# A change to a kernel

A Trainium2 kernel in raw Bass. Each change is traced through the code before it is run; then its result is given, and at the end why.

## The reference

~~~python
import numpy as np
import jax
import jax.numpy as jnp
def _softmax(x, axis=-1):
    return jax.nn.softmax(x, axis=axis)
def _gelu(x):
    return jax.nn.gelu(x, approximate=True)
def _silu(x):
    return jax.nn.silu(x)
def _sigmoid(x):
    return jax.nn.sigmoid(x)
def _layernorm(x, axis=-1, eps=1e-05):
    m = jnp.mean(x, axis=axis, keepdims=True)
    v = jnp.var(x, axis=axis, keepdims=True)
    return (x - m) / jnp.sqrt(v + eps)
def _scatter_add(tgt, idx, src, axis=0):
    return tgt.at[idx].add(src)
def _segment_sum(src, seg, n):
    return jax.ops.segment_sum(src, seg, n)
kernel_name = 'mk_adj_ffn_d1_adj_r2_51ba83'
def setup_inputs(seed: int=0):
    np.random.seed(seed)
    _w = jnp.asarray
    def _rec_inputs():
        import jax
        import jax.numpy as jnp
        _gk = jax.random.key(seed)
        x = -8.776e-05 + 1 * jax.random.normal(jax.random.fold_in(_gk, 1), (10000, 128), jnp.float32)
        _w = (1.0 + jnp.arange(10000, dtype=jnp.float32)) ** (-0.5)
        _w = _w / _w.mean()
        _pij = jnp.clip(0.0004 * _w[:, None] * _w[None, :], 0.0, 1.0)
        _a = jax.random.uniform(jax.random.fold_in(_gk, 2), (10000, 10000)) < _pij
        _a = jnp.logical_or(_a, jnp.eye(10000, dtype=bool))
        _af = _a.astype(jnp.float32)
        _af = _af * jax.random.uniform(jax.random.fold_in(_gk, 3), (10000, 10000), jnp.float32, 0.05, 1)
        adj = _af
        return (x, adj)
    x, adj = _rec_inputs()
    def _L0_gnn_setup():
        import jax, jax.numpy as jnp
        import numpy as np
        N_USER = 10000
        N_ITEM = 10000
        HID = 128
        key = jax.random.key(seed)
        k1, k2, k3, k4, k5, k6, k7 = jax.random.split(key, 7)
        scale = 1.0 / np.sqrt(HID)
        return {'user_feat': jax.random.normal(k1, (N_USER, HID), dtype=jnp.float32), 'item_feat': jax.random.normal(k2, (N_ITEM, HID), dtype=jnp.float32), 'adj': jax.random.uniform(k3, (N_USER, N_ITEM), dtype=jnp.float32), 'W_item': jax.random.uniform(k4, (HID, HID), dtype=jnp.float32, minval=-scale, maxval=scale), 'b_item': jax.random.uniform(k5, (HID,), dtype=jnp.float32, minval=-scale, maxval=scale), 'W_user': jax.random.uniform(k6, (HID, HID), dtype=jnp.float32, minval=-scale, maxval=scale), 'b_user': jax.random.uniform(k7, (HID,), dtype=jnp.float32, minval=-scale, maxval=scale)}
    _L0_gnn_all = _L0_gnn_setup()
    _L0_gnn_in = {k: v for k, v in _L0_gnn_all.items() if k in ('item_feat', 'W_item', 'b_item', 'W_user', 'b_user')}
    del _L0_gnn_all
    def _L0_ffn_setup():
        import jax, jax.numpy as jnp
        import numpy as np
        B, T, D, H, E = (16, 2048, 128, 256, 8)
        key = jax.random.key(seed)
        ks = jax.random.split(key, 5)
        x = jax.random.normal(ks[0], (B, T, D), dtype=jnp.float32)
        gate_w = jax.random.normal(ks[1], (D, E), dtype=jnp.float32) * 0.02
        gate_b = jnp.zeros((E,), dtype=jnp.float32)
        W1 = jax.random.normal(ks[2], (E, D, H), dtype=jnp.float32) * 0.02
        b1 = jnp.zeros((E, H), dtype=jnp.float32)
        W2 = jax.random.normal(ks[3], (E, H, D), dtype=jnp.float32) * 0.02
        b2 = jnp.zeros((E, D), dtype=jnp.float32)
        return {'x': x, 'gate_w': gate_w, 'gate_b': gate_b, 'W1': W1, 'b1': b1, 'W2': W2, 'b2': b2}
    _L0_ffn_all = _L0_ffn_setup()
    _L0_ffn_in = {k: v for k, v in _L0_ffn_all.items() if k in ('gate_w', 'gate_b', 'W1', 'b1', 'W2', 'b2')}
    del _L0_ffn_all
    return {'x': x, 'adj': adj, 'L0_gnn_item_feat': _L0_gnn_in['item_feat'], 'L0_gnn_W_item': _L0_gnn_in['W_item'], 'L0_gnn_b_item': _L0_gnn_in['b_item'], 'L0_gnn_W_user': _L0_gnn_in['W_user'], 'L0_gnn_b_user': _L0_gnn_in['b_user'], 'L0_ffn_gate_w': _L0_ffn_in['gate_w'], 'L0_ffn_gate_b': _L0_ffn_in['gate_b'], 'L0_ffn_W1': _L0_ffn_in['W1'], 'L0_ffn_b1': _L0_ffn_in['b1'], 'L0_ffn_W2': _L0_ffn_in['W2'], 'L0_ffn_b2': _L0_ffn_in['b2']}
def reference(x, adj, L0_gnn_item_feat, L0_gnn_W_item, L0_gnn_b_item, L0_gnn_W_user, L0_gnn_b_user, L0_ffn_gate_w, L0_ffn_gate_b, L0_ffn_W1, L0_ffn_b1, L0_ffn_W2, L0_ffn_b2):
    import jax
    import jax.numpy as jnp
    def _L0_gnn_ref(user_feat, item_feat, adj, W_item, b_item, W_user, b_user):
        import jax, jax.numpy as jnp
        import numpy as np
        N_USER = 10000
        N_ITEM = 10000
        HID = 128
        h = item_feat @ W_item.T + b_item
        b = user_feat @ W_user.T + b_user
        return jax.nn.relu(adj @ h + b)
    def _L0_ffn_ref(x, gate_w, gate_b, W1, b1, W2, b2):
        import jax, jax.numpy as jnp
        import numpy as np
        B, T, D, H, E = (16, 2048, 128, 256, 8)
        Bb, Tt, Dd = x.shape
        Ee = gate_w.shape[1]
        xf = x.reshape(-1, Dd)
        N = xf.shape[0]
        logits = xf @ gate_w + gate_b
        probs = jax.nn.softmax(logits, axis=-1)
        top2_vals, top2_idx = jax.lax.top_k(probs, 2)
        cw = jnp.zeros((N, Ee), dtype=xf.dtype).at[jnp.arange(N)[:, None], top2_idx].add(top2_vals)
        def step(acc, params):
            w1, bb1, w2, bb2, we = params
            h = jax.nn.gelu(xf @ w1 + bb1, approximate=False)
            y = h @ w2 + bb2
            return (acc + we[:, None] * y, None)
        out, _ = jax.lax.scan(step, jnp.zeros_like(xf), (W1, b1, W2, b2, cw.T))
        return out.reshape(Bb, Tt, Dd)
    x = x + _L0_gnn_ref(_layernorm(x, axis=-1), L0_gnn_item_feat, adj, L0_gnn_W_item, L0_gnn_b_item, L0_gnn_W_user, L0_gnn_b_user)
    x = x + _L0_ffn_ref(_layernorm(x, axis=-1)[None], L0_ffn_gate_w, L0_ffn_gate_b, L0_ffn_W1, L0_ffn_b1, L0_ffn_W2, L0_ffn_b2)[0]
    return x
_drawn_inputs = setup_inputs
def setup_inputs(seed=0):
    import zlib
    import numpy as np
    out = dict(_drawn_inputs(seed))
    spreads = {'L0_ffn_gate_b': (0.0, 0.578), 'L0_ffn_b1': (0.0, 0.8), 'L0_ffn_b2': (0.0, 0.435)}
    factors = {'L0_ffn_gate_w': 3.306, 'L0_ffn_W1': 7.752, 'L0_ffn_W2': 7.053}
    for name, (base, spread) in spreads.items():
        noise = np.random.default_rng([zlib.crc32(name.encode()), seed]).standard_normal(out[name].shape)
        drawn = base * np.exp(spread * noise) if base else spread * noise
        out[name] = jnp.asarray(drawn.astype(out[name].dtype))
    for name, factor in factors.items():
        out[name] = (out[name] * factor).astype(out[name].dtype)
    return out
~~~

## The kernel

This version passes the check below. Parts that the changes do not touch are left out, as marked.

~~~python
import concourse.bass as bass
from concourse import mybir
from contextlib import ExitStack
import numpy as np
P = 128
N = 10000
D = 128
E = 8
H = 256
HH = H // P
T = 500
NB = N // T
Q = 4
TQ = T // Q
KT = N // P
KREM = N - KT * P
CT = 2
NC = KT // CT
NPOS = NC + 1
LINE = 1024
RAW = 8
SPL = 4
GT = 3
GD = GT * D
NG = KT // GT
NPAIR = NG // 2
ISLOTS = 5
HBANKS = 4
EPS = 1e-5
LO_ROW = 32
GS = 12
assert NC * CT == KT and NG * GT == KT and NPAIR * 2 == NG
assert NPOS % RAW == 0 and NPOS % SPL == 0
AT_CW = D
AT_TOKEN = D + E
RW = 140
CAP = N + T
SPARE = E * CAP
WW = 2 * H
NBIAS = 4
PER = 2
FIRST = 6
EARLY = 3
LOOPED = PER * (NB - FIRST)
NLATE = LOOPED + EARLY
def full(units):
    return E * (units * TQ - 1) + 1
for _i in range(FIRST, NB + 1):
    for _s in range(PER if _i < NB else EARLY):
        assert 2 * T * (_i - 1) - T * (PER * (_i - FIRST) + _s) >= full(Q)
def late_blocks(waiting):
    found = []
    for units in (Q, 2, 1):
        while waiting >= full(units):
            found.append(units)
            waiting -= units * TQ
    return found + [1] * (E + (waiting - E) // TQ)
LATE = late_blocks(2 * N - T * NLATE)
BLOCKS = NLATE + len(LATE)
def groups_by(p):
    return min(NG + 1, 2 * p // GT + HBANKS) if p >= 0 else 0
def groups_at(p):
    return range(groups_by(p - 1), groups_by(p))
HLAG = 3
def groups_split_at(p):
    return groups_at(0) if p == 0 else groups_at(p - HLAG) if p > HLAG else ()
W_SPLIT = 14
T_TURN, T_BACK, T_GATE, T_PREFIX = 2, 8, 12, 23
U_TURN, U_DENSE = 35, 38
A_RELU, A_STORE, A_NORM, A_EXP, A_USER = 2, 9, 11, 16, 38
V_X1, V_NORM, V_LOGITS, V_PROB, V_COMPARE, V_RANK, V_MASK, V_DEST = 5, 8, 15, 17, 18, 20, 21, 26
V_USTATS, V_UNORM = 14, 32
S_ROWS = 11
APART = 12
S_LOAD = 8
B_TURN, B_UP, B_DOWN, B_ROWS = 8, 13, 19, 25
B_HI, B_GELU, B_GHI, B_KEEP = 11, 16, 17, 23
B_PICK, B_LO, B_META, B_GLO, B_SCALE = 0, 11, 12, 17, 27
def in_pass(i, s):
    return lambda per, back, more=0: i * (PER * per) + (per * (s - PER * FIRST - back) + more)
def numbered(n):
    return lambda per, back, more=0: per * (n - back) + more
def units(n):
    return LATE[n - NLATE] if n >= NLATE else Q
def wide(u):
    return u * TQ + u * TQ % 2
def units_before(n):
    return Q * min(n, NLATE) + sum(LATE[0:max(0, n - NLATE)])
def reuse(n):
    return 1 if n <= NLATE else 2
def slot(n):
    return n % 2 if n < NLATE else n % 4
def slot_reuse(n):
    return 2 if n <= NLATE + 1 else 4
def w_slot(n):
    return n % 2 if n < NLATE else (n - NLATE + 1) % 3
def w_reuse(n):
    return 2 if n <= NLATE else 3
assert NLATE % 2 == 1 and slot(NLATE) == 3 and w_slot(NLATE) == 1
def since(engine, done, value):
    if not (isinstance(value, int) and value <= 0):
        engine.wait_ge(done, value)
def build(nc, adj_main, adj_rem, xR, itemT, item_rem, w_itemT, b_item, w_userT, b_user, gate_w,
          gate_b_rows, w_rows, bias, ident, before, tri, pick, book, tokens, filling, out):
    fp32 = mybir.dt.float32
    fp32r = mybir.dt.float32r
    i32 = mybir.dt.int32
    u32 = mybir.dt.uint32
    ALU = mybir.AluOpType
    ACT = mybir.ActivationFunctionType
    AX = mybir.AxisListType
    lists = nc.dram_tensor("lists", (E * CAP + T, RW), fp32).ap()
    out_tiles = out.rearrange("(n q p) d -> n p q d", q=Q, p=TQ)
    with ExitStack() as ctx:
        def sb(name, shape, dt=fp32):
            return ctx.enter_context(nc.sbuf_tensor(name, shape, dt))
        def bank(name):
            return ctx.enter_context(nc.psum_tensor(name, [P, 512], fp32))
        def sem(name):
            return ctx.enter_context(nc.semaphore(name))
        h_hi = sb("h_hi", [P, (KT + 1) * D], fp32r)
        h_lo = sb("h_lo", [P, (KT + 1) * D], fp32r)
        with ExitStack() as whole:
            raw = [whole.enter_context(nc.sbuf_tensor(f"raw{s}", [P, CT * T], fp32)) for s in range(RAW)]
        a_lo = [sb(f"a_lo{s}", [P, CT * T], fp32r) for s in range(RAW)]
        a_hi = [sb(f"a_hi{s}", [P, CT * T], fp32r) for s in range(SPL)]
        w_item_sb = sb("w_item_sb", [P, D])
        w_user_sb = sb("w_user_sb", [P, D])
        b_user_sb = sb("b_user_sb", [P, 1])
        gate_w_sb = sb("gate_w_sb", [P, E])
        gate_b_sb = sb("gate_b_sb", [P, Q * E])
        w_table = sb("w_table", [P, 2, E * WW], fp32r)
        bias_sb = sb("bias_sb", [P, E * NBIAS])
        ident_sb = sb("ident_sb", [P, P])
        before_sb = sb("before_sb", [P, E * E])
        tri_sb = sb("tri_sb", [P, 2 * P])
        power_sb = sb("power_sb", [TQ, Q])
        r_sb = sb("r_sb", [P, 512])
        xn_sb = sb("xn_sb", [P, T])
        xr_sb = sb("xr_sb", [P, Q * D])
        x1_sb = sb("x1_sb", [P, Q * D])
        rows_sb = sb("rows_sb", [P, Q * RW])
        stats_sb = [sb(f"stats_sb{n}", [TQ, Q * 6]) for n in range(2)]
        mv_sb = [sb(f"mv_sb{n}", [TQ, Q * 2]) for n in range(2)]
        var_sb = [sb(f"var_sb{n}", [TQ, Q]) for n in range(2)]
        rstd_sb = [sb(f"rstd_sb{n}", [TQ, Q]) for n in range(2)]
        logit_sb = sb("logit_sb", [TQ, Q * E])
        top_sb = sb("top_sb", [TQ, Q])
        shift_sb = sb("shift_sb", [TQ, Q * E])
        exp_sb = sb("exp_sb", [TQ, Q * E])
        sum_sb = sb("sum_sb", [TQ, Q])
        inv_sb = sb("inv_sb", [TQ, Q])
        prob_sb = sb("prob_sb", [TQ, Q * E])
        rank_sb = sb("rank_sb", [TQ, Q * E])
        mask_sb = sb("mask_sb", [TQ, (Q + 1) * E])
        dest_sb = sb("dest_sb", [TQ, Q * E])
        dest_at = sb("dest_at", [TQ, 2 * Q], u32)
        book_sb = sb("book_sb", [TQ, 2 * E + 2 * (E + 1)])
        key_sb = sb("key_sb", [TQ, E + 1])
        best_sb = sb("best_sb", [TQ, 1])
        both_sb = sb("both_sb", [TQ, 2 * (E + 1)])
        picked = [sb(f"picked{s}", [TQ, 2], i32) for s in range(4)]
        one_hot = [sb(f"one_hot{s}", [TQ, E + 1]) for s in range(4)]
        taken_sb = sb("taken_sb", [TQ, E])
        ends_at = sb("ends_at", [TQ, E], i32)
        cw_all = sb("cw_all", [TQ, Q * E])
        cw_sb = [sb(f"cw_sb{s}", [TQ, Q]) for s in range(4)]
        tok_at = [sb(f"tok_at{s}", [TQ, Q], u32) for s in range(4)]
        b_block = [sb(f"b_block{s}", [P, NBIAS]) for s in range(3)]
        w_block = [sb(f"w_block{s}", [P, 2, WW], fp32r) for s in range(2)]
        with ExitStack() as first_pass:
            bias_rows = first_pass.enter_context(nc.sbuf_tensor("bias_rows", [P, GD], fp32r))
            pick_sb = first_pass.enter_context(nc.sbuf_tensor("pick_sb", [P, P], fp32r))
        xg_sb = sb("xg_sb", [P, Q * RW])
        g_sb = [sb(f"g_sb{j}", [P, 512]) for j in range(HH)]
        with ExitStack() as first_pass:
            items = [first_pass.enter_context(nc.sbuf_tensor(f"items{s}", [P, 2 * GD], fp32)) for s in range(ISLOTS)]
        xb_hi = sb("xb_hi", [P, T], fp32r)
        xb_lo = sb("xb_lo", [P, T], fp32r)
        g_hi = [sb(f"g_hi{j}", [P, T], fp32r) for j in range(HH)]
        g_lo = [sb(f"g_lo{j}", [P, T], fp32r) for j in range(HH)]
        y_sb = sb("y_sb", [P, T])
        yr_sb = sb("yr_sb", [P, Q * D])
        gt_sb = r_sb[0:TQ, 0:Q * E * E]
        eq_sb = r_sb[0:TQ, Q * E * E:2 * Q * E * E]
        sel_sb = r_sb[0:TQ, 0:2 * Q * E]
        halves = lambda t: [t[:, 0:T], t[:, T:2 * T]]
        works = [dict(rows=xg_sb, hi=xb_hi, lo=xb_lo, g=g_sb, g_hi=g_hi, g_lo=g_lo, y=y_sb),
                 dict(rows=raw[0], hi=a_hi[0], lo=a_lo[4], g=halves(raw[1]), g_hi=halves(a_hi[1]), g_lo=halves(a_lo[5]), y=raw[2])]
        added_rows = [yr_sb, raw[3], raw[6], raw[7]]
        experts = [(w_block[s][:, 0, :], w_block[s][:, 1, :]) for s in range(2)] + [(a_hi[2][:, 0:WW], a_hi[3][:, 0:WW])]
        def work(n):
            return works[0] if n <= NLATE else works[(n - NLATE) % 2]
        def yr_slot(n):
            return 0 if n < NLATE else (n - NLATE + 1) % 4
        def yr_reuse(n):
            return 1 if n < NLATE else 4
        acc = bank("acc")
        ps_x = bank("ps_x")
        ps_v = bank("ps_v")
        ps_g = bank("ps_g")
        ps_b = bank("ps_b")
        ps_z = [bank(f"ps_z{j}") for j in range(HH)]
        ps_y = bank("ps_y")
        ps_h = [ps_v, ps_g, ps_b, ps_z[0]]
        w_item_landed = sem("w_item_landed")
        b_item_landed = sem("b_item_landed")
        pick_landed = sem("pick_landed")
        const_landed = sem("const_landed")
        filled = sem("filled")
        item_landed = [sem(f"item_landed{s}") for s in range(ISLOTS)]
        bias_hi_ready = sem("bias_hi_ready")
        bias_ready = sem("bias_ready")
        h_product = sem("h_product")
        h_hi_ready = sem("h_hi_ready")
        h_ready = sem("h_ready")
        w_landed = [sem(f"w_landed{n}") for n in range(E // 2)]
        w_hi_ready = sem("w_hi_ready")
        w_ready = sem("w_ready")
        power_ready = sem("power_ready")
        raw_landed = [sem(f"raw_landed{s}") for s in range(RAW)]
        hi_ready = sem("hi_ready")
        lo_ready = sem("lo_ready")
        adj_used = sem("adj_used")
        xr_landed = sem("xr_landed")
        u_stats = sem("u_stats")
        u_moments = sem("u_moments")
        u_var = sem("u_var")
        u_rstd = sem("u_rstd")
        u_normed = sem("u_normed")
        u_turned = sem("u_turned")
        u_kept = sem("u_kept")
        u_dense = sem("u_dense")
        relu_ready = sem("relu_ready")
        x1_ready = sem("x1_ready")
        x1_stored = sem("x1_stored")
        t_turned = sem("t_turned")
        t_stats = sem("t_stats")
        t_moments = sem("t_moments")
        var_clear = sem("var_clear")
        t_var = sem("t_var")
        t_rstd = sem("t_rstd")
        t_normed = sem("t_normed")
        t_back = sem("t_back")
        xn_ready = sem("xn_ready")
        logits_done = sem("logits_done")
        gate_step = sem("gate_step")
        shift_ready = sem("shift_ready")
        exp_ready = sem("exp_ready")
        rank_ready = sem("rank_ready")
        mask_ready = sem("mask_ready")
        row_ready = sem("row_ready")
        prefix_done = sem("prefix_done")
        base_ready = sem("base_ready")
        dest_ready = sem("dest_ready")
        scattered = sem("scattered")
        ends_ready = sem("ends_ready")
        ends_filled = sem("ends_filled")
        pick_step = sem("pick_step")
        picked_ready = sem("picked_ready")
        rows_landed = [sem(f"rows_landed{s}") for s in range(2)]
        w_copied = sem("w_copied")
        w_parted = sem("w_parted")
        meta_step = sem("meta_step")
        meta_ready = sem("meta_ready")
        x_turned = sem("x_turned")
        x_hi_ready = sem("x_hi_ready")
        x_lo_ready = sem("x_lo_ready")
        z_done = sem("z_done")
        gelu_ready = sem("gelu_ready")
        g_hi_ready = sem("g_hi_ready")
        g_lo_ready = sem("g_lo_ready")
        down_done = sem("down_done")
        y_kept = sem("y_kept")
        y_turned = sem("y_turned")
        y_ready = sem("y_ready")
        added = sem("added")
        block = ctx.enter_context(nc.Block())
        def val(ap):
            return ap.bitcast(fp32)
        def quarters(ap, width):
            return ap.rearrange("p (q c) -> p q c", c=width)
        ends = book_sb[:, 0:E]
        less = book_sb[:, E:2 * E]
        choices = book_sb[:, 2 * E:]
        next_row = book_sb[:, 2 * E:3 * E]
        b_item_raw = xn_sb
        pick_raw = xn_sb[:, D:2 * D]
        landing = [x1_sb, r_sb, g_sb[0], g_sb[1]]
        consts = [(ident_sb, ident), (w_user_sb, w_userT), (b_user_sb, b_user), (gate_w_sb, gate_w),
                  (gate_b_sb, gate_b_rows), (bias_sb, bias), (before_sb, before), (tri_sb, tri), (book_sb, book)]
        N_CONST = 16 * (len(consts) + 1 + len(landing))
        @block.sync
        def _(sp):
            def load_items(c):
                if c >= ISLOTS:
                    sp.wait_ge(h_product, 2 * (c - ISLOTS) + 2)
                if c < NPAIR:
                    sp.dma_start(items[c % ISLOTS][:, :], itemT[c]).then_inc(item_landed[c % ISLOTS], 16)
                else:
                    sp.dma_start(items[c % ISLOTS][:, 0:KREM], item_rem).then_inc(item_landed[c % ISLOTS], 16)
            def load_step(i, p):
                s = p % RAW
                if not (isinstance(i, int) and i == 0 and p < RAW):
                    sp.wait_ge(adj_used, i * NPOS + (p - RAW + 1))
                if p < NC:
                    sp.dma_start(raw[s][:, :], adj_main[i, p, :, 0:CT * T]).then_inc(raw_landed[s], 16)
                else:
                    sp.dma_start(raw[s][0:KREM, 0:T], adj_rem[i]).then_inc(raw_landed[s], 16)
            def load_xr(i):
                sp.dma_start(xr_sb[0:TQ, :], xR[i]).then_inc(xr_landed, 16)
            def load_block(n, tiles):
                u = units(n)
                sp.wait_ge(picked_ready, n + 1)
                at = sp.value_load(picked[slot(n)][0:1, 0:1], min_val=0, max_val=SPARE)
                sp.wait_ge(scattered, 16 * 2 * Q * tiles)
                since(sp, x_turned, n + 1 - reuse(n))
                since(sp, meta_ready, 2 * (n + 1 - reuse(n)))
                sp.dma_start(work(n)["rows"][0:TQ, 0:u * RW],
                             lists[bass.ds(at, u * TQ), :].rearrange("(p c) w -> p (c w)", c=u)).then_inc(rows_landed[n % 2], 16)
            def one_pass(i, with_blocks):
                for p in range(NPOS):
                    load_step(i, p)
                    if p == S_ROWS:
                        sp.wait_ge(x1_ready, i)
                        load_xr(i)
                    for s in range(PER if with_blocks else 0):
                        if p == S_LOAD + s * APART:
                            load_block(PER * (i - FIRST) + s, i - 1)
            for p in range(NPOS):
                if p < 3:
                    load_items(p)
                elif p % 3 == 0 and p // 3 + 2 <= NPAIR:
                    load_items(p // 3 + 2)
                load_step(0, p)
                if p == RAW:
                    load_xr(0)
            with sp.Fori(1, FIRST) as i:
                one_pass(i, False)
            for i in range(FIRST, NB):
                one_pass(i, True)
            for n in range(LOOPED, NLATE):
                load_block(n, NB - 1)
            sp.wait_ge(ends_ready, 1)
            for e in range(E):
                at = sp.value_load(ends_at[0:1, e:e + 1], min_val=0, max_val=E * CAP - T)
                sp.dma_start(lists[bass.ds(at, TQ), :], filling[0:TQ, :]).then_inc(ends_filled, 16)
            sp.wait_ge(ends_filled, 16 * E)
            sp.wait_ge(adj_used, NB * NPOS)
            for n in range(NLATE, BLOCKS):
                load_block(n, NB)
        @block.gpsimd
        def _(pool):
            nc.gpsimd.memset(power_sb[:, :], -0.5).then_inc(power_ready, 1)
            for dst, src in consts:
                pool.dma_start(dst[:, :], src).then_inc(const_landed, 16)
            pool.dma_start(rows_sb[0:TQ, :].bitcast(i32), tokens).then_inc(const_landed, 16)
            for e, landed in enumerate(landing):
                pool.dma_start(landed[:, :], w_rows[:, e * WW:(e + 1) * WW]).then_inc(const_landed, 16)
            pool.dma_start(lists[E * CAP:E * CAP + T, :], filling).then_inc(filled, 16)
            pool.dma_start(out[N:N + T, :], filling[:, 0:D]).then_inc(filled, 16)
            pool.wait_ge(power_ready, 1)
            def user(i):
                pool.wait_ge(u_var, i + 1)
                nc.gpsimd.tensor_tensor(rstd_sb[0][:, :], var_sb[0][:, :], power_sb[:, :], ALU.pow).then_inc(u_rstd, 1)
            def tail(i):
                pool.wait_ge(t_var, i)
                nc.gpsimd.tensor_tensor(rstd_sb[1][:, :], var_sb[1][:, :], power_sb[:, :], ALU.pow).then_inc(t_rstd, 1)
            def dispatch(i):
                pool.wait_ge(t_normed, i)
                pool.wait_ge(row_ready, 2 * i)
                pool.wait_ge(dest_ready, i)
                for k in range(2):
                    for q in range(Q):
                        j = k * Q + q
                        pool.indirect_dma_start(
                            lists, bass.IndirectOffsetOnAxis(dest_at[:, j:j + 1], 0),
                            rows_sb[0:TQ, q * RW:(q + 1) * RW], None).then_inc(scattered, 16)
            def weights(n):
                pool.wait_ge(picked_ready, n + 1)
                at = pool.value_load(picked[slot(n)][0:1, 1:2], min_val=0, max_val=E - 1)
                since(pool, down_done, n - 1)
                since(pool, y_kept, n - 1)
                nc.gpsimd.tensor_copy(w_block[n % 2][:, :, :], w_table[:, :, bass.ds(at * WW, WW)]).then_inc(w_copied, 1)
                nc.gpsimd.tensor_copy(b_block[n % 2][:, :], bias_sb[:, bass.ds(at * NBIAS, NBIAS)]).then_inc(w_copied, 1)
            def add(n, tiles):
                pool.wait_ge(y_ready, n + 1)
                since(pool, added, 16 * (units_before(n)))
                pool.wait_ge(x1_stored, 16 * tiles)
                yr = added_rows[yr_slot(n)]
                for c in range(units(n)):
                    pool.indirect_dma_start(
                        out, bass.IndirectOffsetOnAxis(tok_at[slot(n)][:, c:c + 1], 0),
                        yr[0:TQ, c * D:(c + 1) * D], None, compute_op=ALU.add).then_inc(added, 16)
            user(0)
            for e in range(len(landing), E):
                pool.wait_ge(w_ready, e - len(landing) + 1)
                pool.dma_start(landing[e - len(landing)][:, :], w_rows[:, e * WW:(e + 1) * WW]).then_inc(w_landed[e - len(landing)], 16)
            for i in range(1, FIRST):
                tail(i)
                user(i)
                dispatch(i)
            pool.wait_ge(w_ready, E)
            pool.wait_ge(filled, 32)
            for i in range(FIRST, NB):
                n = PER * (i - FIRST)
                weights(n)
                tail(i)
                if n:
                    add(n - 1, i - 2)
                user(i)
                weights(n + 1)
                add(n, i - 1)
                dispatch(i)
            weights(LOOPED)
            tail(NB)
            add(LOOPED - 1, NB - 2)
            weights(LOOPED + 1)
            add(LOOPED, NB - 1)
            weights(LOOPED + 2)
            add(LOOPED + 1, NB - 1)
            dispatch(NB)
            add(LOOPED + 2, NB - 1)
            for n in range(NLATE, BLOCKS):
                add(n, NB)
            pool.wait_ge(added, 16 * units_before(BLOCKS))
        @block.scalar
        def _(act):
            act.dma_start(b_item_raw[0:1, 0:D], b_item).then_inc(b_item_landed, 16)
            act.dma_start(w_item_sb[:, :], w_itemT).then_inc(w_item_landed, 16)
            act.dma_start(pick_raw, pick).then_inc(pick_landed, 16)
            def h_hi_part(b, at, rows, cols, product):
                act.wait_ge(h_product, product)
                nc.scalar.activation(h_hi[0:rows, at], ps_h[b][0:rows, 0:cols], ACT.Copy).then_inc(h_hi_ready, 1)
            def h_hi_group(g):
                if g < NG:
                    h_hi_part(g % HBANKS, slice(g * GD, (g + 1) * GD), P, GD, g + 1)
                else:
                    act.wait_ge(bias_hi_ready, 1)
                    h_hi_part(g % HBANKS, slice(KT * D, (KT + 1) * D), KREM, D, g + 1)
            def split_hi(i, p):
                s, q = p % RAW, p % SPL
                act.wait_ge(raw_landed[s], i * (16 * (NPOS // RAW)) + 16 * (p // RAW + 1))
                if not (isinstance(i, int) and i == 0 and p < SPL):
                    act.wait_ge(adj_used, i * NPOS + (p - SPL + 1))
                rows, cols = (P, CT * T) if p < NC else (KREM, T)
                nc.scalar.activation(a_hi[q][0:rows, 0:cols], raw[s][0:rows, 0:cols],
                                     ACT.Copy).then_inc(hi_ready, 1)
            def weights(p):
                e, odd = divmod(p - W_SPLIT, 2)
                if p >= W_SPLIT and odd == 0 and e < E:
                    if e < len(landing):
                        act.wait_ge(const_landed, N_CONST)
                    else:
                        act.wait_ge(w_landed[e - len(landing)], 16)
                    nc.scalar.activation(w_table[:, 0, e * WW:e * WW + WW], landing[e % len(landing)][:, :], ACT.Copy).then_inc(w_hi_ready, 1)
            def user(i, p):
                if p == A_USER:
                    act.wait_ge(u_turned, i + 1)
                    nc.scalar.activation(xn_sb[:, :], ps_x[:, 0:T], ACT.Copy).then_inc(u_kept, 1)
            def tail(i, p):
                if p == A_RELU:
                    act.wait_ge(adj_used, i * NPOS)
                    nc.scalar.activation(r_sb[:, 0:T], acc[:, 0:T], ACT.Relu, bias=b_user_sb[:, 0:1]).then_inc(relu_ready, 1)
                if p == A_STORE:
                    act.wait_ge(x1_ready, i)
                    act.dma_start(out_tiles[i - 1], quarters(x1_sb[0:TQ, :], D)).then_inc(x1_stored, 16)
                if p == A_NORM:
                    act.wait_ge(t_back, i)
                    nc.scalar.activation(xn_sb[:, :], ps_x[:, 0:T], ACT.Copy).then_inc(xn_ready, 1)
                if p == A_EXP:
                    act.wait_ge(shift_ready, i)
                    nc.scalar.activation(exp_sb[:, :], shift_sb[:, :], ACT.Exp).then_inc(exp_ready, 1)
            def split_rows(count, w, back, u):
                act.wait_ge(x_turned, count(1, -1))
                since(act, z_done, count(HH, back - 1))
                nc.scalar.activation(w["hi"][:, 0:wide(u)], ps_b[:, 0:wide(u)], ACT.Copy).then_inc(x_hi_ready, 1)
            def gelu(count, w, back, ws, u):
                for j in range(HH):
                    act.wait_ge(z_done, count(HH, 0, j + 1))
                    since(act, g_lo_ready, count(HH, back - 1))
                    nc.scalar.activation(w["g"][j][:, 0:wide(u)], ps_z[j][:, 0:wide(u)], ACT.Gelu,
                                         bias=b_block[ws][:, j:j + 1]).then_inc(gelu_ready, 1)
            def split_g(count, w, back, u):
                since(act, down_done, count(1, back - 1))
                for j in range(HH):
                    act.wait_ge(gelu_ready, count(HH, 0, j + 1))
                    nc.scalar.activation(w["g_hi"][j][:, 0:wide(u)], w["g"][j][:, 0:wide(u)], ACT.Copy).then_inc(g_hi_ready, 1)
            def keep(count, w, back, ws, u):
                act.wait_ge(down_done, count(1, -1))
                since(act, y_turned, count(1, back - 1))
                nc.scalar.activation(w["y"][:, 0:wide(u)], ps_y[:, 0:wide(u)], ACT.Identity,
                                     bias=b_block[ws][:, HH:HH + 1]).then_inc(y_kept, 1)
            def copy_expert(n):
                act.wait_ge(picked_ready, n + 1)
                at = act.value_load(picked[slot(n)][0:1, 1:2], min_val=0, max_val=E - 1)
                act.wait_ge(down_done, n + 1 - w_reuse(n))
                act.wait_ge(y_kept, n + 1 - w_reuse(n))
                for half in range(2):
                    nc.scalar.activation(experts[w_slot(n)][half], w_table[:, half, bass.ds(at * WW, WW)], ACT.Copy).then_inc(w_parted, 1)
                nc.scalar.activation(b_block[w_slot(n)][:, :], bias_sb[:, bass.ds(at * NBIAS, NBIAS)], ACT.Copy).then_inc(w_parted, 1)
            def blocks(i, p, per):
                w = works[0]
                for s in range(per):
                    at = p - s * APART
                    if at == B_HI:
                        split_rows(in_pass(i, s), w, 1, Q)
                    if at == B_GELU:
                        gelu(in_pass(i, s), w, 1, s % 2, Q)
                    if at == B_GHI:
                        split_g(in_pass(i, s), w, 1, Q)
                    if at == B_KEEP:
                        keep(in_pass(i, s), w, 1, s % 2, Q)
            def one_pass(i, with_tail, with_blocks):
                for p in range(NPOS):
                    split_hi(i, p)
                    if not with_tail:
                        for g in groups_split_at(p):
                            h_hi_group(g)
                        weights(p)
                    if with_tail:
                        tail(i, p)
                    if with_blocks:
                        blocks(i, p, PER)
                    user(i, p)
            one_pass(0, False, False)
            with act.Fori(1, FIRST) as i:
                one_pass(i, True, False)
            one_pass(FIRST, True, True)
            with act.Fori(FIRST + 1, NB) as i:
                one_pass(i, True, True)
            for p in range(NPOS + APART):
                tail(NB, p)
                blocks(NB, p, EARLY)
            copy_expert(NLATE)
            for n in range(NLATE - 1, BLOCKS + 1):
                if NLATE <= n < BLOCKS:
                    gelu(numbered(n), work(n), reuse(n), w_slot(n), units(n))
                if NLATE <= n + 1 < BLOCKS:
                    split_rows(numbered(n + 1), work(n + 1), reuse(n + 1), units(n + 1))
                if NLATE <= n < BLOCKS:
                    split_g(numbered(n), work(n), reuse(n), units(n))
                if NLATE <= n - 1 < BLOCKS:
                    keep(numbered(n - 1), work(n - 1), reuse(n - 1), w_slot(n - 1), units(n - 1))
                if NLATE + 1 <= n + 2 < BLOCKS:
                    copy_expert(n + 2)
            act.wait_ge(x1_stored, 16 * NB)
        @block.vector
        def _(dve):
# ... lines 550 to 564 left out
            def h_lo_part(b, at, rows, cols, ready):
                dve.wait_ge(h_hi_ready, ready)
                nc.vector.tensor_tensor(h_lo[0:rows, at], ps_h[b][0:rows, 0:cols], val(h_hi[0:rows, at]),
                                        ALU.subtract).then_inc(h_ready, 1)
            def h_lo_group(g):
                if g < NG:
                    h_lo_part(g % HBANKS, slice(g * GD, (g + 1) * GD), P, GD, g + 1)
                else:
                    h_lo_part(g % HBANKS, slice(KT * D, (KT + 1) * D), KREM, D, g + 1)
            def split_lo(i, p):
                s, q = p % RAW, p % SPL
                dve.wait_ge(hi_ready, i * NPOS + (p + 1))
                rows, cols = (P, CT * T) if p < NC else (KREM, T)
                nc.vector.tensor_tensor(a_lo[s][0:rows, 0:cols], raw[s][0:rows, 0:cols],
                                        val(a_hi[q][0:rows, 0:cols]), ALU.subtract).then_inc(lo_ready, 1)
            def weights(p):
                e, odd = divmod(p - W_SPLIT, 2)
                if p >= W_SPLIT and odd == 1 and e < E:
                    dve.wait_ge(w_hi_ready, e + 1)
                    nc.vector.tensor_tensor(w_table[:, 1, e * WW:e * WW + WW], landing[e % len(landing)][:, :],
                                            val(w_table[:, 0, e * WW:e * WW + WW]), ALU.subtract).then_inc(w_ready, 1)
            def moments(n, rows, stats_done, moments_done, var_done, count):
                for q in range(Q):
                    last = nc.vector.bn_stats(stats_sb[n][:, q * 6:(q + 1) * 6], rows[:, q * D:(q + 1) * D])
                last.then_inc(stats_done, 1)
                dve.wait_ge(stats_done, count)
                nc.vector.memset(var_sb[n][:, :], 0.0).then_inc(var_clear, 1)
                for q in range(Q):
                    last = nc.vector.bn_aggr(mv_sb[n][:, q * 2:(q + 1) * 2], stats_sb[n][:, q * 6:(q + 1) * 6])
                last.then_inc(moments_done, 1)
                dve.wait_ge(moments_done, count)
                nc.vector.tensor_scalar(var_sb[n][:, :], quarters(mv_sb[n][:, :], 2)[:, :, 1], EPS, None,
                                        ALU.add).then_inc(var_done, 1)
            def normalise(n, out_rows, width, rows, done):
                for q in range(Q):
                    last = nc.vector.tensor_scalar(out_rows[:, q * width:q * width + D], rows[:, q * D:(q + 1) * D],
                                                   mv_sb[n][:, 2 * q:2 * q + 1], rstd_sb[n][:, q:q + 1],
                                                   ALU.subtract, ALU.mult)
                last.then_inc(done, 1)
            def user(i, p):
                if p == V_USTATS:
                    dve.wait_ge(xr_landed, i * 16 + 16)
                    moments(0, xr_sb[0:TQ, :], u_stats, u_moments, u_var, i + 1)
                if p == V_UNORM:
                    dve.wait_ge(u_rstd, i + 1)
                    since(dve, x1_stored, i * 16)
                    normalise(0, x1_sb[0:TQ, :], D, xr_sb[0:TQ, :], u_normed)
# ... lines 612 to 703 left out
            def split_rows(count, w, u):
                dve.wait_ge(x_hi_ready, count(1, -1))
                nc.vector.tensor_tensor(w["lo"][:, 0:wide(u)], ps_b[:, 0:wide(u)], val(w["hi"][:, 0:wide(u)]), ALU.subtract).then_inc(x_lo_ready, 1)
            def read_meta(count, w, s, load, before_it, u):
                row_meta = quarters(w["rows"][0:TQ, 0:u * RW], RW)
                dve.wait_ge(rows_landed[load], count(8, 0, 16 - 8 * load))
                since(dve, meta_ready, count(2, 0))
                nc.vector.tensor_tensor(quarters(cw_all[:, 0:u * E], E), row_meta[:, :, AT_CW:AT_CW + E],
                                        one_hot[s][:, 0:E].unsqueeze(1).to_broadcast([TQ, u, E]), ALU.mult).then_inc(meta_step, 1)
                since(dve, added, before_it)
                nc.vector.tensor_copy(tok_at[s][:, 0:u], row_meta[:, :, AT_TOKEN].bitcast(u32)).then_inc(meta_ready, 1)
                dve.wait_ge(meta_step, count(1, -1))
                nc.vector.tensor_reduce(cw_sb[s][:, 0:u], quarters(cw_all[:, 0:u * E], E), AX.X, ALU.add).then_inc(meta_ready, 1)
            def split_g(count, w, u):
                for j in range(HH):
                    dve.wait_ge(g_hi_ready, count(HH, 0, j + 1))
                    nc.vector.tensor_tensor(w["g_lo"][j][:, 0:wide(u)], w["g"][j][:, 0:wide(u)], val(w["g_hi"][j][:, 0:wide(u)]),
                                            ALU.subtract).then_inc(g_lo_ready, 1)
            def scale(count, yr, s, before_it, u):
                dve.wait_ge(y_turned, count(1, -1))
                dve.wait_ge(meta_ready, count(2, -1))
                since(dve, added, before_it)
                nc.vector.tensor_tensor(quarters(yr[0:TQ, 0:u * D], D), quarters(ps_v[0:TQ, 0:u * D], D),
                                        cw_sb[s][:, 0:u].unsqueeze(2).to_broadcast([TQ, u, D]), ALU.mult).then_inc(y_ready, 1)
# ... lines 728 to 741 left out
            def late_pick(n):
                pick_block(numbered(n), slot(n), slot_reuse(n), NB, units(n))
            def one_pass(i, with_tail, with_blocks):
                for p in range(NPOS):
                    split_lo(i, p)
                    if not with_tail:
                        for g in groups_split_at(p):
                            h_lo_group(g)
                        weights(p)
                    if with_tail:
                        tail(i, p)
                    if with_blocks:
                        blocks(i, p, PER)
                    user(i, p)
# ... lines 756 to 770 left out
            for n in range(NLATE - 1, BLOCKS + 2):
                if NLATE + 2 <= n + 3 < BLOCKS:
                    late_pick(n + 3)
                if NLATE <= n + 1 < BLOCKS:
                    split_rows(numbered(n + 1), work(n + 1), units(n + 1))
                if NLATE <= n < BLOCKS:
                    split_g(numbered(n), work(n), units(n))
                if NLATE <= n - 2 < BLOCKS:
                    scale(numbered(n - 2), added_rows[yr_slot(n - 2)], slot(n - 2), 16 * units_before(n - 1 - yr_reuse(n - 2)), units(n - 2))
                if NLATE <= n + 1 < BLOCKS:
                    read_meta(numbered(n + 1), work(n + 1), slot(n + 1), (n + 1) % 2,
                              16 * units_before(n + 2 - slot_reuse(n + 1)), units(n + 1))
        @block.tensor
        def _(pe):
# ... lines 785 to 800 left out
            def h_for(p):
                for g in groups_at(p):
                    h_group(g)
                pe.wait_ge(h_ready, min((CT * p + CT - 1) // GT, NG) + 1 if p < NC else NG + 1)
# ... lines 805 to 818 left out
            def back(rows, width, done):
                for q in range(Q):
                    last = nc.tensor.transpose(ps_x[:, q * TQ:(q + 1) * TQ], rows[0:TQ, q * width:q * width + D],
                                               ident_sb[0:TQ, 0:TQ])
                last.then_inc(done, 1)
            def user(i, p):
                if p == U_TURN:
                    pe.wait_ge(u_normed, i + 1)
                    back(x1_sb, D, u_turned)
                if p == U_DENSE:
                    pe.wait_ge(u_kept, i + 1)
                    nc.tensor.matmul(acc[:, 0:T], w_user_sb[:, :], xn_sb[:, :], start=False, stop=False).then_inc(u_dense, 1)
# ... lines 831 to 855 left out
            def turn_rows(count, w, load, u):
                pe.wait_ge(rows_landed[load], count(8, 0, 16 - 8 * load))
                since(pe, x_lo_ready, count(1, 0))
                for c in range(u):
                    last = nc.tensor.transpose(ps_b[:, c * TQ:(c + 1) * TQ], w["rows"][0:TQ, c * RW:c * RW + D],
                                               ident_sb[0:TQ, 0:TQ])
                last.then_inc(x_turned, 1)
            def up(count, w, expert, u):
                pe.wait_ge(x_lo_ready, count(1, -1))
                since(pe, gelu_ready, count(HH, 0))
                x_hi, x_lo = w["hi"][:, 0:wide(u)], w["lo"][:, 0:wide(u)]
                for j in range(HH):
                    w_hi, w_lo = (half[:, j * P:(j + 1) * P] for half in expert)
                    z = ps_z[j][:, 0:wide(u)]
                    nc.tensor.matmul(z, w_hi, x_hi, start=True, stop=False)
                    nc.tensor.matmul(z, w_hi, x_lo, start=False, stop=False)
                    nc.tensor.matmul(z, w_lo, x_hi, start=False, stop=True).then_inc(z_done, 1)
            def down(count, w, expert, u):
                since(pe, y_kept, count(1, 0))
                y = ps_y[:, 0:wide(u)]
                for j in range(HH):
                    pe.wait_ge(g_lo_ready, count(HH, 0, j + 1))
                    w_hi, w_lo = (half[:, H + j * D:H + (j + 1) * D] for half in expert)
                    hi, lo = w["g_hi"][j][:, 0:wide(u)], w["g_lo"][j][:, 0:wide(u)]
                    nc.tensor.matmul(y, w_hi, hi, start=(j == 0), stop=False)
                    nc.tensor.matmul(y, w_hi, lo, start=False, stop=False)
                    last = nc.tensor.matmul(y, w_lo, hi, start=False, stop=(j == HH - 1))
                last.then_inc(down_done, 1)
            def to_rows(count, w, u):
                pe.wait_ge(y_kept, count(1, -1))
                since(pe, y_ready, count(1, 0))
                for c in range(u):
                    last = nc.tensor.transpose(ps_v[0:TQ, c * D:(c + 1) * D], w["y"][:, c * TQ:(c + 1) * TQ], ident_sb[:, :])
                last.then_inc(y_turned, 1)
# ... lines 890 to 925 left out
            for n in range(NLATE - 1, BLOCKS + 2):
                if NLATE <= n < BLOCKS:
                    pe.wait_ge(w_parted, 3 * (n - NLATE + 1))
                    up(numbered(n), work(n), experts[w_slot(n)], units(n))
                if NLATE <= n + 1 < BLOCKS:
                    turn_rows(numbered(n + 1), work(n + 1), (n + 1) % 2, units(n + 1))
                if NLATE <= n - 1 < BLOCKS:
                    down(numbered(n - 1), work(n - 1), experts[w_slot(n - 1)], units(n - 1))
                if NLATE <= n - 2 < BLOCKS:
                    to_rows(numbered(n - 2), work(n - 2), units(n - 2))
def kernel(x, adj, L0_gnn_item_feat, L0_gnn_W_item, L0_gnn_b_item, L0_gnn_W_user, L0_gnn_b_user, L0_ffn_gate_w,
           L0_ffn_gate_b, L0_ffn_W1, L0_ffn_b1, L0_ffn_W2, L0_ffn_b2):
# ... lines 938 to 945 left out
    before = _np.tril(_np.ones((E, E), _np.float32), -1)
# ... lines 947 to 952 left out
    tokens[:, :, AT_TOKEN] = _np.arange(Q)[None, :] * TQ + _np.arange(TQ)[:, None] - T
    filling = _np.zeros((T, RW), _np.int32)
    filling[:, AT_TOKEN] = N + _np.arange(T)
    bias = _np.zeros((P, E, NBIAS), _np.float32)
    bias[:, :, 0:HH] = b1.reshape(E, HH, P).transpose(2, 0, 1)
# ... lines 958 to 962 left out
    arrays = {
# ... lines 964 to 973 left out
        "gate_b_rows": _np.broadcast_to(_np.tile(gate_b, Q), (P, Q * E)),
# ... lines 975 to 981 left out
        "tokens": tokens.reshape(TQ, Q * RW),
        "filling": filling.view(_np.float32),
    }
    arrays = {f"in_{name}": _np.ascontiguousarray(a) for name, a in arrays.items()}
    nc = _bacc.Bacc("TRN2", target_bir_lowering=False, num_devices=1)
    args = [nc.dram_tensor(name, a.shape, _mybir.dt.from_np(a.dtype), kind="ExternalInput").ap()
            for name, a in arrays.items()]
    args.append(nc.dram_tensor("out", (N + T, D), _mybir.dt.float32, kind="ExternalOutput").ap())
    build(nc, *args)
    r = _run(nc, [arrays], core_ids=[0])
    return r.results[0]["out"][:N]
~~~

## The check

Each version is built for the chip and then run in the instruction-level simulator with its race detector on. The run must end, and the outputs must be finite and agree with the reference within bounds. A version can fail by a data race, a semaphore race, a deadlock, NaN or inf, wrong values, a read of memory that it has not written, or a refusal by the build. The simulator fills memory that was never written with NaN and refuses most reads of bytes that still belong to an earlier tile. The race detector takes semaphore waits and drains, with what follows from them, as order. Queue order serves between TensorE's matmuls and transposes, except in the row-tile case below; on another engine it does not order a compute instruction's write after an earlier compute instruction's read, whatever the distance. It also counts as data races, when nothing orders them, two engines on one PSUM bank and 32-partition quadrant, reads included; two matmuls from different row tiles of one tiling mode into one bank and quadrant; and two Pool instructions in which different Q7 cores both read or both write the same 16 partitions, the cores being counted from each operand's start partition. A wait on an engine's compute instruction covers its earlier compute instructions. Most reads of SBUF or PSUM bytes last written under another tensor's name are refused, padding included.

## Change 1, to the kernel above

~~~diff
--- before.py
+++ after.py
@@ -50,11 +50,11 @@
         assert 2 * T * (_i - 1) - T * (PER * (_i - FIRST) + _s) >= full(Q)
 def late_blocks(waiting):
     found = []
-    for units in (Q, 2, 1):
+    for units in (Q,):
         while waiting >= full(units):
             found.append(units)
             waiting -= units * TQ
-    return found + [1] * (E + (waiting - E) // TQ)
+    return found + [Q] * (E + (waiting - E) // T)
 LATE = late_blocks(2 * N - T * NLATE)
 BLOCKS = NLATE + len(LATE)
 def groups_by(p):
@@ -344,7 +344,7 @@
             sp.wait_ge(ends_ready, 1)
             for e in range(E):
                 at = sp.value_load(ends_at[0:1, e:e + 1], min_val=0, max_val=E * CAP - T)
-                sp.dma_start(lists[bass.ds(at, TQ), :], filling[0:TQ, :]).then_inc(ends_filled, 16)
+                sp.dma_start(lists[bass.ds(at, T), :], filling).then_inc(ends_filled, 16)
             sp.wait_ge(ends_filled, 16 * E)
             sp.wait_ge(adj_used, NB * NPOS)
             for n in range(NLATE, BLOCKS):
~~~

### Trace

1. Hunk 1 changes the `LATE` list: sizes drop from (Q, 2, 1) to Q alone, and the remainder becomes blocks of Q counted by T. It moves `BLOCKS`, `units(n)`, `units_before(n)` and the late waits and slice widths that depend on them. Hunk 2 widens the eight writes of `filling` behind each expert's list from TQ=125 to T=500 rows; it touches `lists` and `ends_filled`.

2. Numbers. LOOPED = 2*14 = 28, NLATE = 31, and waiting = 20000-15500 = 4500. full(4) = 8*499+1 = 3993. The old list was 2 blocks of 4, 7 of 2, 7 of 1, then 14 of 1: 30 blocks. New: 4500 and 4000 pass the test, leaving 3500; then 8+(3492//500) = 14. LATE is 16 blocks of 4, BLOCKS = 47.

3. Do 14 blocks drain 3500 rows over eight experts? The sum of ceil(c/500) is at most (3500+8*499)//500 = 7492//500 = 14. This suffices if each pick takes a nonempty list. `pick_block` is left out; its call receives `units(n)`, and `choices` has two groups of E+1 entries, the first with a spare. Nothing printed contradicts the count.

4. Does a partial block read unwritten rows? `load_block` reads `lists[bass.ds(at, u * TQ), :]` with u=4, so 500 rows starting below the end, reaching at most end+498. Hunk 2 writes [end, end+500). The wait `sp.wait_ge(ends_filled, 16 * E)` is exactly eight DMAs of 16 and stands before the late loads. Closed; with only 125 rows it would have failed.

5. Do the wider fills hit something? An expert has CAP = N+T = 10500 rows and at most 10000 entries, so end+500 stays in its region. The bound `max_val=E * CAP - T` plus T gives E*CAP, inside the tensor. Source `filling` is (500, 140), matching the destination. Tile NB's scatters write below the ends. Blocks 28 to 30 read below them too, since the assert with `full(Q)` demands a full list for each. So no byte overlaps the fills, even unordered.

6. Spare block: at = SPARE = E*CAP, 500 rows, ending at E*CAP+T, the tensor's size. Those rows come from `lists[E * CAP:E * CAP + T, :]`; Pool does `pool.wait_ge(filled, 32)` before dispatch(6), and SP waits for `scattered` 16*8*20 = 2560, which includes that dispatch. Ordered.

7. Are token indices repeated inside one accumulating scatter? Filler row j carries N+j, j in 0..499. Column c takes rows p*4+c, so the 125 indices differ, real ones included, provided a block holds each token once: an expert's list does. Targets reach N+499, inside (N+T, D), zeroed by the second `filled` DMA. The DMA page of the Trainium skill says duplicates within one scatter lose adds; none exist. Between scatters, each `add` issues up to four DMAs behind one wait; their columns hold disjoint tokens, and the next block waits for `16 * (units_before(n))`. Filler has zero weights and rows, so it adds 0 times a finite y.

8. Widths. Rows: 4*140 = 560 in `xg_sb` (560) or raw[0] (1000). hi, lo, g, y: wide(4) = 500, against at least T each. yr: 512 in `yr_sb` or raw[3], raw[6], raw[7] of 1000. PSUM: 500 columns in ps_b, ps_z, ps_y and 512 in ps_v, one bank each. `tok_at` and `cw_sb` have Q columns.

9. Aliases. `raw` is released before `a_lo` is allocated, so they may share bytes. Late work uses raw 0, 1, 2, 3, 6, 7 and a_lo 4, 5: different slots, so larger widths meet nothing. Reads in `turn_rows`, `to_rows` and `add` cover only columns written with the same u.

10. Late counters. Block 31: `rows_landed[1]` at 8*31+8 = 256, the sixteenth odd load. Block 46: `rows_landed[0]` at 8*46+16 = 384, the 24th even load. Both independent of u. `added` before block 33: 16*132; slot(37)=slot(33), and read_meta(37) waits 16*units_before(34) = 16*136 = 2176, covering 33. yr for block 37 waits on `units_before(38-4)`, the same. Final: 124+64 = 188 DMAs, 3008, matching `16 * units_before(BLOCKS)`.

11. Does a shorter loop starve a wait? `w_parted` reaches 3*16 = 48 at n=46, and copy_expert runs for 31..46. late_pick covers 33..46; the picks of 31 and 32 lie in omitted lines whose count does not change. PE and DVE loops end at BLOCKS+1, so to_rows and scale reach 46. Closed.

12. Weighing: no fault found. The riskiest new access is the 500-row read of a partial list, closed by `lists[bass.ds(at, T), :]` with the `ends_filled` wait. Residual doubt lies in unseen `pick_block`. Forecast: passes.

Verdict before the run: it passes the check (chance of passing: 91 in 100).

### Result

The version passed the check. It also gave the right result on a Trainium2 chip.

## Why change 1 passed

A near version produced NaN or inf:

~~~text
NonfiniteError: lists has 3220 nan elements, 4.6%
~~~

From that version to this one:

~~~diff
--- before.py
+++ after.py
@@ -345,5 +345,5 @@
             for e in range(E):
                 at = sp.value_load(ends_at[0:1, e:e + 1], min_val=0, max_val=E * CAP - T)
-                sp.dma_start(lists[bass.ds(at, TQ), :], filling[0:TQ, :]).then_inc(ends_filled, 16)
+                sp.dma_start(lists[bass.ds(at, T), :], filling).then_inc(ends_filled, 16)
             sp.wait_ge(ends_filled, 16 * E)
             sp.wait_ge(adj_used, NB * NPOS)
~~~

The place that could break most easily is a late block taken from a list with fewer than 500 rows left. In the original, blocks of 4 and 2 units were issued only while `waiting >= full(units)`, which guarantees some expert a full block. Only the closing 1-unit blocks could be partial, so 125 filler rows were enough.

Now the closing 14 blocks have `Q` units, and `load_block` reads `lists[bass.ds(at, u * TQ), :]`, 500 rows. With one real row it reaches 499 rows past the end. `sp.dma_start(lists[bass.ds(at, T), :], filling)` writes 500 rows from the end, one more than that reach, and `sp.wait_ge(ends_filled, 16 * E)` puts all eight fills before the late loads.

The near version filled only `TQ` rows. Its message fits one such load: 500 × 140 = 70000 elements, and 3220 of them are 4.6%, exactly 23 rows. Likely that block held 352 real rows and 125 filler rows, leaving 23 unwritten. The message does not name the block. The rule that unwritten memory is NaN comes from the check; the extent comes from the code.

The wider fill stays inside an expert's region: at most 10000 rows plus 500 equals `CAP`. The block count also holds: (3500 + 8 × 499)//500 = 14.

The trace in hindsight. The forecast was right. Step 4 decided it: it matched the 500-row read with the 500-row fill and stated that "with only 125 rows it would have failed", which the near version's run confirms. The recount agrees: 30 old late blocks, 16 new ones, `BLOCKS` 47, waits of 256 and 384 on `rows_landed`, 2176 and 3008 on `added`, 48 on `w_parted`. Step 3 rested on the left-out `pick_block` taking a nonempty list each time, and step 11 on omitted lines for the picks of blocks 31 and 32. The passing run settles both doubts for the checked inputs.

To carry over. When the last, possibly partial blocks of a list are made larger, check that the initialised padding behind each list's end covers a whole new block less one row, stays in its region, and is waited for before the load.
